# A change to a kernel

A Trainium2 kernel in Tile. Each change is traced through the code before it is run; then its result is given, and at the end why.

## The inputs

The reference program's inputs, by name, type and shape:

~~~text
x: float32 [4, 256, 256]
itok_BxS_13_99985: int32 [4, 256]
ctx_2048: float32 [4, 256, 256]
itok_BxS_0_1023: int32 [4, 256]
mask_BxSx4224_bf0: bool [4, 256, 528]
L0_ffn_gate_w: float32 [256, 768]
L0_ffn_up_w: float32 [256, 768]
L0_ffn_down_w: float32 [768, 256]
L0_ffn_gate_scale: float32 [768]
L0_ffn_up_scale: float32 [768]
L0_ffn_down_scale: float32 [256]
L1_ffn_w1: float32 [704, 256]
L1_ffn_w2: float32 [256, 704]
L1_ffn_w3: float32 [704, 256]
L2_xattn_wq: float32 [256, 256]
L2_xattn_wk: float32 [256, 256]
L2_xattn_wv: float32 [256, 256]
L2_xattn_wo: float32 [256, 256]
L2_ffn_gate_w: float32 [1024, 256]
L2_ffn_gate_b: float32 [1024]
L2_ffn_val_w: float32 [1024, 256]
L2_ffn_val_b: float32 [1024]
L2_ffn_out_w: float32 [256, 1024]
L2_ffn_out_b: float32 [256]
L3_xattn_W_kvc: float32 [256, 64]
L3_xattn_W_dq: float32 [256, 96]
L3_xattn_W_uq: float32 [96, 2048]
L3_xattn_W_qr: float32 [96, 1024]
L3_xattn_W_uk: float32 [64, 2048]
L3_xattn_W_kr: float32 [64, 64]
L3_xattn_W_uv: float32 [64, 2048]
L3_xattn_W_o: float32 [2048, 256]
L3_ffn_gate_w: float32 [256, 64]
L3_ffn_gate_proj_w: float32 [64, 256, 96]
L3_ffn_up_proj_w: float32 [64, 256, 96]
L3_ffn_down_proj_w: float32 [64, 96, 256]
~~~

## The kernel

This version passes the check below. Parts that the changes do not touch are left out, as marked.

~~~python
from contextlib import ExitStack
import numpy as np
import concourse.bacc as bacc
import concourse.bass as bass
import concourse.tile as tile
from concourse import mybir
from concourse._compat import with_exitstack
from concourse.bass_utils import run_bass_kernel_spmd
from concourse.masks import make_identity
F32 = mybir.dt.float32
BF16 = mybir.dt.bfloat16
I32 = mybir.dt.int32
AF = mybir.ActivationFunctionType
ALU = mybir.AluOpType
AX = mybir.AxisListType
P = 128
B, S, D = 4, 256, 256
NTOK = B * S
NT = NTOK // P
CH = 512
NCH = NTOK // CH
TPC = CH // P
LN_EPS = 1e-5
QEPS = 1e-5
ROUND = 1.5 * 2.0**23
# ... lines 26 to 30 left out
H3, HD3, R3, QC3, KVC3, LOOKBACK = 16, 128, 64, 96, 64, 8
NEG = 1e30
E3, I3, K3 = 64, 96, 8
GU_GROUP, DN_GROUP = 4, 8
CAP = 192
RPP = 2 * CAP // P
NROWS = E3 * CAP
NPAIR = NTOK * K3
HW = D + 2
def chunks_of(n):
    return [(i, min(P, n - i)) for i in range(0, n, P)]
@with_exitstack
def model(ctx: ExitStack, tc: tile.TileContext, a: dict, out: bass.AP):
    nc = tc.nc
    PSUM = bass.MemoryType.PSUM
    const = ctx.enter_context(tc.tile_pool(name="const", bufs=1))
    psum = ctx.enter_context(tc.tile_pool(name="psum", bufs=2, space=PSUM))
    small = ctx.enter_context(tc.tile_pool(name="small", bufs=6))
    before_experts = ExitStack()
    stage = before_experts.enter_context(tc.tile_pool(name="stage", bufs=8))
    acts = before_experts.enter_context(tc.tile_pool(name="acts", bufs=2))
    dram = ctx.enter_context(tc.tile_pool(name="dram", bufs=1, space=bass.MemoryType.DRAM))
    def ps_mm(shape, name):
        return psum.tile(shape, F32, tag="mm", name=name, bufs=4)
    def ps_tp(shape, name, dtype=F32):
        return psum.tile(shape, dtype, tag="tp", name=name, bufs=2)
    def ps_acc(shape, name):
        return psum.tile(shape, F32, tag="acc", name=name, bufs=2)
    def staged(parts, cols, name):
        t = stage.tile([P, K3 * HW], F32, tag="stg", name=name)
        return t[:parts, :cols]
    def act2(shape, name, dtype=F32):
        return acts.tile(shape, dtype, tag="act2", name=name, bufs=12)
    def act4(shape, name):
        return acts.tile(shape, F32, tag="act4", name=name, bufs=8)
    def scal(n, name):
        return small.tile([P, n], F32, tag=f"s{n}", name=name)
    xb = [const.tile([P, 2, D], F32, tag=f"x{b}", name=f"x{b}") for b in range(B)]
    def x_t(t):
        return xb[t // 2][:, t % 2, :]
    for b in range(B):
        nc.sync.dma_start(xb[b], a["x"][b].rearrange("(h p) d -> p h d", p=P))
    ctxT = const.tile([P, 2, NTOK], F32, tag="ctxT", name="ctxT")
    nc.scalar.dma_start(ctxT, a["ctxT"].rearrange("(c p) r -> p c r", p=P))
    ids = const.tile([P, 2 * NT], I32, tag="ids", name="ids")
    nc.sync.dma_start(ids, a["ids"])
    ident = const.tile([P, P], F32, tag="ident", name="ident")
    make_identity(nc, ident)
    identb = const.tile([P, P], BF16, tag="identb", name="identb")
    nc.vector.tensor_copy(identb, ident)
    ones = const.tile([P, P], F32, tag="ones", name="ones")
    nc.gpsimd.memset(ones, 1.0)
    mhalf = const.tile([P, 1], F32, tag="mhalf", name="mhalf")
# ... lines 84 to 96 left out
    sc0 = const.tile([P, 12], F32, tag="sc0", name="sc0")
    nc.sync.dma_start(sc0, a["w0_scales"])
    def row_bcast(name, n):
        t = const.tile([P, n], F32, tag=name, name=name)
        nc.sync.dma_start(t, a[name].partition_broadcast(P))
        return t
    dsc0 = row_bcast("w0_dscale", D)
    cx = const.tile([P, NT, D], F32, tag="cx", name="cx")
    nc.sync.dma_start(cx, a["ctx"].rearrange("b (h p) d -> p (b h) d", p=P))
    hs = dram.tile([NROWS, HW], F32, tag="hs", name="hs")
    yd = dram.tile([NPAIR, D], F32, tag="yd", name="yd")
    blank = const.tile([P, HW], F32, tag="blank", name="blank")
# ... lines 109 to 118 left out
    def layernorm(t, pool=None):
        st = small.tile([P, 6], F32, tag="bst", name="bst")
        nc.vector.bn_stats(st, x_t(t))
        mv = scal(2, "mv")
        nc.vector.bn_aggr(mv, st)
        rstd = scal(1, "rstd")
        nc.gpsimd.tensor_scalar(rstd, mv[:, 1:2], LN_EPS, None, ALU.add)
        nc.gpsimd.tensor_tensor(rstd, rstd, mhalf, ALU.pow)
        h = (pool or acts).tile([P, D], F32, tag="h", name="h", bufs=2 if pool else 4)
        nc.vector.tensor_scalar(h, x_t(t), mv[:, 0:1], rstd, ALU.subtract, ALU.mult)
        return h
    def ln_transposed(c):
        hT = act4([P, 2, CH], "hT")
        for k in range(TPC):
            h = layernorm(c * TPC + k)
            tp = ps_tp([P, 2, P], "tp_h")
            for dc in range(2):
                nc.tensor.transpose(tp[:, dc, :], h[:, dc * P : (dc + 1) * P], ident)
            nc.scalar.copy(hT[:, :, k * P : (k + 1) * P], tp)
        return hT
    def add_to_x(t, y):
        nc.vector.tensor_add(x_t(t), y, x_t(t))
    def softmax_rows(e, s, rows, scale):
        nb = scal(rows, "nb")
        nc.vector.tensor_reduce(nb, s, AX.X, ALU.max, negate=True)
        if scale != 1.0:
            nc.gpsimd.tensor_scalar(nb, nb, scale, None, ALU.mult)
        tot = scal(rows, "tot")
        for r in range(rows):
            nc.scalar.activation(
                e[:, r, :], s[:, r, :], AF.Exp, bias=nb[:, r : r + 1], scale=scale,
                accum_out=tot[:, r : r + 1],
            )
        inv = scal(rows, "inv")
        nc.vector.reciprocal(inv, tot)
        for r in range(rows):
            nc.vector.tensor_scalar_mul(e[:, r, :], e[:, r, :], inv[:, r : r + 1])
    def fp8_round(w):
        m = act4(w.shape, "q8")
        nc.vector.tensor_scalar(
            m.bitcast(I32), w.bitcast(I32), 0x7F800000, None, ALU.bitwise_and
        )
        nc.vector.tensor_scalar(m, m, 2.0**-6, 1.5 * 2.0**20, ALU.max, ALU.mult)
        nc.vector.tensor_add(w, w, m)
        nc.vector.tensor_sub(w, w, m)
        nc.vector.tensor_scalar(m, w, 1.1 * 2.0**119, 0.0, ALU.mult, ALU.mult)
        nc.gpsimd.tensor_add(w, w, m)
    def ternary(parts, n_weights, name):
        ab = scal(len(parts), name + "_ab")
        nc.gpsimd.memset(ab, 0.0)
        for k, (w, _) in enumerate(parts):
            nc.vector.tensor_reduce(
                ab[: w.shape[0], k : k + 1], w, AX.X, ALU.add, apply_absolute_value=True
            )
        ps = ps_acc([P, len(parts)], "ps_ab")
        nc.tensor.matmul(ps, ones, ab, start=True, stop=True)
        mean = const.tile([P, 1], F32, tag=name + "_m", name=name + "_m")
        nc.vector.tensor_reduce(mean, ps, AX.X, ALU.add)
        nc.vector.tensor_scalar(mean, mean, 1.0 / n_weights, QEPS, ALU.mult, ALU.max)
        inv = scal(1, name + "_i")
        nc.vector.reciprocal(inv, mean)
        for w, q in parts:
            r = inv[: w.shape[0]]
            nc.vector.tensor_scalar(w, w, r, 1.0, ALU.mult, ALU.min)
            nc.vector.tensor_scalar(w, w, -1.0, ROUND, ALU.max, ALU.add)
            nc.vector.tensor_scalar(q, w, ROUND, None, ALU.subtract)
        return mean
    def quantise(src, n, c_w):
        am = scal(1, "am")
        nc.vector.tensor_reduce(am, src, AX.X, ALU.max, apply_absolute_value=True)
# ... lines 189 to 202 left out
    def transposed_bf16(q, n):
        cs = chunks_of(n)
        tp = ps_tp([P, len(cs), P], "tp_q", BF16)
        qT = act2([P, len(cs), P], "qT", BF16)
        for k, (o, w) in enumerate(cs):
            nc.tensor.transpose(tp[:w, k, :], q[:, o : o + w], identb)
        full = n // P
        nc.scalar.copy(qT[:, :full, :], tp[:, :full, :])
        if n % P:
            nc.scalar.copy(qT[: n % P, full, :], tp[: n % P, full, :])
        return qT
    idf = const.tile([P, 2 * NT], F32, tag="idf", name="idf")
    nc.vector.tensor_copy(idf, ids)
    emask = const.tile([P, E0, NT], F32, tag="emask", name="emask")
# ... lines 217 to 227 left out
    def ctx_rows(dc, b, o, n):
        return ctxT[:, dc, b * S + o : b * S + o + n]
    for c in range(NCH):
        hT = ln_transposed(c)
# ... lines 232 to 275 left out
    for c in range(NCH):
        hT = ln_transposed(c)
# ... lines 278 to 291 left out
        for k in range(TPC):
# ... lines 293 to 298 left out
            ys = acts.tile([P, D], F32, tag="ys", name="ys", bufs=2)
            nc.vector.tensor_mul(ys, y, dsc0)
            nc.gpsimd.tensor_add(x_t(c * TPC + k), ys, x_t(c * TPC + k))
    q1 = [const.tile([P, 2 * I1], BF16, tag=f"q1{k}", name=f"q1{k}") for k in range(2)]
    q12 = const.tile([P, 6 * D], BF16, tag="q12", name="q12")
# ... lines 304 to 375 left out
        for k, (_, w) in enumerate(cs):
# ... lines 377 to 381 left out
    q2 = [const.tile([P, 2 * I2], BF16, tag=f"q2{k}", name=f"q2{k}") for k in range(3)]
    mean2 = [ternary([(st2[k], q2[k])], I2 * D, f"t2{k}") for k in range(3)]
    w3 = {}
    for name, cols in (("w3_kvc", KVC3), ("w3_dq", QC3)):
        w3[name] = const.tile([P, 2, cols], F32, tag=name, name=name)
        nc.sync.dma_start(w3[name], a[name].rearrange("(c p) e -> p c e", p=P))
    for name in ("w3_kr", "w3_krot"):
        w3[name] = const.tile([KVC3, R3], F32, tag=name, name=name)
        nc.sync.dma_start(w3[name], a[name])
    rope = const.tile([P, 2, S], F32, tag="rope", name="rope")
    nc.sync.dma_start(rope[KVC3:, :, :], a["rope"])
    wq3 = staged(QC3, H3 * P, "wq3").rearrange("c (h k) -> c h k", h=H3)
    nc.sync.dma_start(wq3[:, :, KVC3:], a["w3_qr"].rearrange("c (h r) -> c h r", h=H3))
    wrot3 = const.tile([QC3, H3, R3], F32, tag="wrot3", name="wrot3")
    nc.sync.dma_start(wrot3, a["w3_qrot"].rearrange("c (h r) -> c h r", h=H3))
# ... lines 397 to 410 left out
    gate3 = const.tile([P, 2, E3], F32, tag="gate3", name="gate3")
    nc.sync.dma_start(gate3, a["w3_gate"].rearrange("(c p) e -> p c e", p=P))
    for c in range(NCH):
        hT = ln_transposed(c)
# ... lines 415 to 436 left out
        for bb in range(CH // S):
# ... lines 438 to 473 left out
    for t in range(NT):
# ... lines 475 to 500 left out
        ys = acts.tile([P, D], F32, tag="ys", name="ys", bufs=2)
        nc.vector.scalar_tensor_tensor(ys, y, ko, b2o, ALU.mult, ALU.add)
        nc.gpsimd.tensor_add(x_t(t), ys, x_t(t))
    for g in range(2):
        ps = ps_mm([QC3, 8, KVC3], "ps_A")
# ... lines 506 to 509 left out
        nc.vector.tensor_copy(wq3[:, g * 8 : (g + 1) * 8, :KVC3], ps)
    bo3 = staged(P, H3 // 2 * D, "bo3").rearrange("p (h e) -> p h e", h=H3 // 2)
    for hp in range(H3 // 2):
        ps = ps_acc([P, D], "ps_B")
# ... lines 514 to 520 left out
    kcat = const.tile([P, NTOK], F32, tag="kcat", name="kcat")
    kvc = const.tile([P, NT, KVC3], F32, tag="kvc", name="kvc")
    lat, rot = slice(0, KVC3), slice(KVC3, P)
    def rotated(dst, raw, turned):
        parts = []
        for k, src in enumerate((raw, turned)):
            t = act2([P, CH // S, S], "rt")
            nc.vector.tensor_mul(
                t[rot],
                src[rot, :].rearrange("p (b s) -> p b s", s=S),
                rope[rot, k, :].unsqueeze(1).to_broadcast([R3, CH // S, S]),
            )
            parts.append(t)
        nc.gpsimd.tensor_add(dst.rearrange("p (b s) -> p b s", s=S), parts[0][rot], parts[1][rot])
    for c in range(NCH):
        cols = slice(c * CH, (c + 1) * CH)
        ps = ps_mm([P, CH], "ps_kv")
        for dc in range(2):
            nc.tensor.matmul(
                ps[lat, :], w3["w3_kvc"][:, dc, :], ctxT[:, dc, cols], start=dc == 0, stop=dc == 1
            )
        nc.scalar.copy(kcat[lat, cols], ps[lat, :])
        raw, turned = ps_mm([P, CH], "ps_kr"), ps_mm([P, CH], "ps_kt")
        nc.tensor.matmul(raw[rot, :], w3["w3_kr"], kcat[lat, cols], start=True, stop=True)
        nc.tensor.matmul(turned[rot, :], w3["w3_krot"], kcat[lat, cols], start=True, stop=True)
        rotated(kcat[rot, cols], raw, turned)
    for t in range(NT):
        ps = ps_acc([P, KVC3], "ps_kvc")
        for dc in range(2):
            nc.tensor.matmul(
                ps, ctxT[:, dc, t * P : (t + 1) * P], w3["w3_kvc"][:, dc, :],
                start=dc == 0, stop=dc == 1,
            )
        nc.vector.tensor_copy(kvc[:, t, :], ps)
    kpos_i = const.tile([P, S], I32, tag="kpos_i", name="kpos_i")
    nc.gpsimd.iota(kpos_i, pattern=[[1, S]], base=0, channel_multiplier=0)
    kpos = const.tile([P, S], F32, tag="kpos", name="kpos")
    nc.vector.tensor_copy(kpos, kpos_i)
    wmask = staged(P, NT * S, "wmask").rearrange("p (t k) -> p t k", t=NT)
    for t in range(NT):
        d = acts.tile([P, S], F32, tag="ys", name="d", bufs=2)
        nc.vector.tensor_scalar(d, kpos, idf[:, NT + t : NT + t + 1], None, ALU.subtract)
        m = wmask[:, t, :]
        nc.vector.tensor_scalar(m, d, 0.0, None, ALU.is_le)
        nc.vector.scalar_tensor_tensor(m, d, float(-LOOKBACK), m, ALU.is_ge, ALU.mult)
        nc.vector.tensor_scalar(m, m, 1.0, NEG, ALU.subtract, ALU.mult)
    for c in range(NCH):
        hT = ln_transposed(c)
        ps = ps_mm([QC3, CH], "ps_qc")
        for dc in range(2):
            nc.tensor.matmul(
                ps, w3["w3_dq"][:, dc, :], hT[:, dc, :], start=dc == 0, stop=dc == 1
            )
        qc = act2([QC3, CH], "qc")
        nc.scalar.copy(qc, ps)
        uT = [act4([P, 2, CH], "uT") for _ in range(H3 // 4)]
        for hd in range(H3):
            raw, turned = ps_mm([P, CH], "ps_q"), ps_mm([P, CH], "ps_qt")
            nc.tensor.matmul(raw, wq3[:, hd, :], qc, start=True, stop=True)
            nc.tensor.matmul(turned[rot, :], wrot3[:, hd, :], qc, start=True, stop=True)
            qcat = act2([P, CH], "qcat")
            nc.scalar.copy(qcat[lat, :], raw[lat, :])
            rotated(qcat[rot, :], raw, turned)
            ur = slice((hd % 2) * KVC3, (hd % 2 + 1) * KVC3)
            for bb in range(CH // S):
                b, o = c * (CH // S) + bb, bb * S
                s = ps_mm([P, 2, S], "ps_s3")
                for qt in range(2):
                    nc.tensor.matmul(
                        s[:, qt, :], qcat[:, o + qt * P : o + (qt + 1) * P],
                        kcat[:, b * S : (b + 1) * S], start=True, stop=True,
                    )
                e = act2([P, 2, S], "e3")
                nc.vector.scalar_tensor_tensor(
                    e, s, (HD3 + R3) ** -0.5, wmask[:, 2 * b : 2 * b + 2, :], ALU.mult, ALU.add
                )
                softmax_rows(e, e, 2, 1.0)
                tp = ps_tp([P, 2, S], "tp_e3")
                for kc in range(2):
                    for qt in range(2):
                        nc.tensor.transpose(
                            tp[:, kc, qt * P : (qt + 1) * P], e[:, qt, kc * P : (kc + 1) * P], ident
                        )
                eT = act2([P, 2, S], "eT3")
                nc.scalar.copy(eT, tp)
                pu = ps_acc([P, S], "ps_u3")
                for kc in range(2):
                    nc.tensor.matmul(
                        pu[ur, :], kvc[:, 2 * b + kc, :], eT[:, kc, :], start=kc == 0, stop=kc == 1
                    )
                nc.scalar.copy(uT[hd // 4][ur, hd // 2 % 2, o : o + S], pu[ur, :])
        for k in range(TPC):
            y = ps_acc([P, D], "ps_y")
            for hp in range(H3 // 2):
                nc.tensor.matmul(
                    y, uT[hp // 2][:, hp % 2, k * P : (k + 1) * P], bo3[:, hp, :],
                    start=hp == 0, stop=hp == H3 // 2 - 1,
                )
            add_to_x(c * TPC + k, y)
    tri = const.tile([P, P], BF16, tag="tri", name="tri")
# ... lines 621 to 623 left out
        channel_multiplier=-1,
    )
    onesb = const.tile([P, P], BF16, tag="onesb", name="onesb")
    nc.gpsimd.memset(onesb, 1.0)
    first_i = const.tile([P, E3], I32, tag="first_i", name="first_i")
    nc.gpsimd.iota(first_i, pattern=[[-CAP, E3]], base=NROWS, channel_multiplier=0)
    first = const.tile([P, E3], F32, tag="first", name="first")
    nc.vector.tensor_copy(first, first_i)
    sel = const.tile([P, NT, E3], BF16, tag="sel", name="sel")
    rwo = const.tile([P, NT, E3], F32, tag="rwo", name="rwo")
    slots = const.tile([P, NT, K3], I32, tag="slots", name="slots")
    over = const.tile([P, NT], F32, tag="over", name="over")
    puts = []
    for c in range(NCH):
        hT = act4([P, 2, CH], "hT")
        for k in range(TPC):
            t = c * TPC + k
            h = layernorm(t)
            tp = ps_tp([P, 2, P], "tp_h")
            for dc in range(2):
                nc.tensor.transpose(tp[:, dc, :], h[:, dc * P : (dc + 1) * P], ident)
            nc.scalar.copy(hT[:, :, k * P : (k + 1) * P], tp)
            ps = ps_acc([P, E3], "ps_l")
            for dc in range(2):
                nc.tensor.matmul(
                    ps, hT[:, dc, k * P : (k + 1) * P], gate3[:, dc, :],
                    start=dc == 0, stop=dc == 1,
                )
            lg = acts.tile([P, E3], F32, tag="lg", name="lg", bufs=2)
            nc.vector.tensor_copy(lg, ps)
            top = scal(K3, "top")
            nc.vector.max(top, lg)
            rest = acts.tile([P, E3], F32, tag="rest", name="rest", bufs=2)
            nc.vector.match_replace(rest, top, lg, -3.0e38)
            nc.vector.tensor_tensor(sel[:, t, :], rest, lg, ALU.not_equal)
            pos = ps_acc([P, E3], "ps_pos")
            for u in range(t + 1):
                nc.tensor.matmul(
                    pos, onesb if u < t else tri, sel[:, u, :], start=u == 0, stop=u == t
                )
            ok = acts.tile([P, E3], F32, tag="ok", name="ok", bufs=2)
            nc.vector.scalar_tensor_tensor(ok, pos, float(CAP), sel[:, t, :], ALU.is_lt, ALU.mult)
            v = acts.tile([P, E3], F32, tag="v", name="v", bufs=2)
# ... lines 667 to 673 left out
            nb = scal(1, "nb1")
            nc.vector.tensor_scalar(nb, top[:, 0:1], -1.0, None, ALU.mult)
            nc.scalar.activation(lg, lg, AF.Exp, bias=nb)
# ... lines 677 to 682 left out
            nc.vector.tensor_sub(rwo[:, t, :], lg, ok)
            nc.vector.tensor_reduce(over[:, t : t + 1], rwo[:, t, :], AX.X, ALU.max)
            eq = act2([P, K3, E3], "eq")
# ... lines 686 to 690 left out
            hx = staged(P, K3 * HW, "hx").rearrange("p (j d) -> p j d", j=K3)
            nc.gpsimd.iota(
                hx[:, :, D : D + 1].bitcast(I32), pattern=[[1, K3], [0, 1]], base=t * P * K3,
                channel_multiplier=K3,
            )
            nc.scalar.copy(hx[:, :, :D], h.unsqueeze(1).to_broadcast([P, K3, D]))
            nc.vector.tensor_reduce(hx[:, :, D + 1], eq, AX.X, ALU.add)
            for j in range(K3):
                put = nc.gpsimd.indirect_dma_start(
                    out=hs[:, :],
                    out_offset=bass.IndirectOffsetOnAxis(ap=slots[:, t, j : j + 1], axis=0),
                    in_=hx[:, j, :], in_offset=None, bounds_check=NROWS - 1, oob_is_err=False,
# ... lines 703 to 705 left out
                puts.append(put.ins)
    before_experts.close()
    moe = ctx.enter_context(tc.tile_pool(name="moe", bufs=2, reuse_waits="tile"))
    def moe_tile(shape, tag, bufs):
        return moe.tile(shape, F32, tag=tag, name=tag, bufs=bufs)
    backs = []
    for p in range(E3 // 2):
# ... lines 713 to 719 left out
        rows = slice(e * CAP, (e + 2) * CAP)
        hb = moe_tile([P, RPP, HW], "hb", 4)
        ld = nc.sync.dma_start(
            hb.rearrange("p j d -> p (j d)"), hs[rows, :].rearrange("(p j) d -> p (j d)", p=P)
        )
        for put in puts:
            tc.add_manual_dep(
                ld.ins, put.name,
                mybir.DependencyInfo(mybir.DependencyClass.Sync, mybir.DependencyReason.DATA),
                reason="the table is whole",
            )
        hbT = moe_tile([P, 2, RPP, P], "hbT", 2)
        for dc in range(2):
# ... lines 733 to 736 left out
        pg, pu = ps_mm([I3, 2, RPP, P // 2], "ps_g3"), ps_mm([I3, 2, RPP, P // 2], "ps_u3")
        for k, ps in enumerate((pg, pu)):
# ... lines 739 to 775 left out
    ps = ps_acc([P, NT], "ps_over")
    nc.tensor.matmul(ps, ones, over, start=True, stop=True)
    left = scal(1, "left")
    nc.vector.tensor_reduce(left, ps, AX.X, ALU.add)
    left_i = small.tile([P, 1], I32, tag="left_i", name="left_i", bufs=1)
    nc.vector.tensor_scalar(left_i, left, 0.0, None, ALU.is_gt)
    rv = nc.values_load(left_i[0:1, 0:1], min_val=0, max_val=1)
    with tc.If(rv > 0):
        hTs = [moe_tile([P, 2, CH], "hT_left", 2) for _ in range(NCH)]
        for t in range(NT):
            h = layernorm(t, moe)
# ... lines 787 to 813 left out
    for t in range(NT):
        gat = moe_tile([P, K3, D], "gat", 3)
        ld = nc.sync.dma_start(
            gat, yd[t * P * K3 : (t + 1) * P * K3, :].rearrange("(p j) d -> p j d", p=P)
        )
        for back in backs:
            tc.add_manual_dep(
# ... lines 821 to 833 left out
def finish(nc, xb, out):
    for b in range(B):
        nc.sync.dma_start(out[b].rearrange("(h p) d -> p h d", p=P), xb[b])
def rope_tables():
    half = R3 // 2
    inv = (1.0 / np.float32(10000.0) ** (np.arange(half, dtype=np.float32) / np.float32(half)))
    ang = np.arange(S, dtype=np.float32)[None, :] * inv.astype(np.float32)[:, None]
    cos, sin = np.cos(ang), np.sin(ang)
    return np.stack(
        [np.concatenate([cos, cos]), np.concatenate([-sin, sin])], axis=1
    ).astype(np.float32)
def halves_swapped(w, n):
    r, c = w.shape
    return w.reshape(r, c // n, 2, n // 2)[:, :, ::-1].reshape(r, c)
def by_head_transposed(w, n_heads):
    return w.reshape(w.shape[0], n_heads, -1).transpose(2, 1, 0)
def laid_out(i):
    by_tile = lambda v: v.reshape(NT, P).T
    cols = lambda v: v.reshape(-1, P).T
    gu = np.stack([i["L3_ffn_gate_proj_w"], i["L3_ffn_up_proj_w"]])
    arrays = {
# ... lines 855 to 880 left out
        "w3_qr": i["L3_xattn_W_qr"],
        "w3_qrot": halves_swapped(i["L3_xattn_W_qr"], R3),
# ... lines 883 to 892 left out
def kernel(**inputs):
# ... lines 894 to 896 left out
    for name, v in arrays.items():
        in_map[f"in_{name}"] = v
        aps[name] = nc.dram_tensor(
            f"in_{name}", v.shape, mybir.dt.from_np(v.dtype), kind="ExternalInput"
        ).ap()
    out = nc.dram_tensor("out", (B, S, D), F32, kind="ExternalOutput").ap()
# ... lines 903 to 907 left out
~~~

## The check

Each version is built for the chip and then run in the instruction-level simulator with its race detector on. The run must end, and the outputs must be finite and agree with the reference within bounds. A version can fail by a data race, a semaphore race, a deadlock, NaN or inf, wrong values, a read of memory that it has not written, or a refusal by the build. The simulator fills memory that was never written with NaN and refuses most reads of bytes that still belong to an earlier tile. Tile gives a tile its slot at its first write; tiles of one tag take their slots in the order in which the code first writes them, while other ready work may be reordered; a deadlock over slots is found when the kernel is built.

## Change 1, to the kernel above

~~~diff
--- before.py
+++ after.py
@@ -1,4 +1,5 @@
 from contextlib import ExitStack
+from functools import partial
 import numpy as np
 import concourse.bacc as bacc
 import concourse.bass as bass
@@ -31,6 +32,7 @@
 H3, HD3, R3, QC3, KVC3, LOOKBACK = 16, 128, 64, 96, 64, 8
 NEG = 1e30
 E3, I3, K3 = 64, 96, 8
+ORDERED = {mybir.EngineType.PE, mybir.EngineType.DVE, mybir.EngineType.Activation}
 GU_GROUP, DN_GROUP = 4, 8
 CAP = 192
 RPP = 2 * CAP // P
@@ -48,7 +50,8 @@
     small = ctx.enter_context(tc.tile_pool(name="small", bufs=6))
     before_experts = ExitStack()
     stage = before_experts.enter_context(tc.tile_pool(name="stage", bufs=8))
-    acts = before_experts.enter_context(tc.tile_pool(name="acts", bufs=2))
+    before_attention = before_experts.enter_context(ExitStack())
+    acts = before_attention.enter_context(tc.tile_pool(name="acts", bufs=2))
     dram = ctx.enter_context(tc.tile_pool(name="dram", bufs=1, space=bass.MemoryType.DRAM))
     def ps_mm(shape, name):
         return psum.tile(shape, F32, tag="mm", name=name, bufs=4)
@@ -116,7 +119,7 @@
         hs[:, :].rearrange("(p j) d -> p j d", p=P),
         blank.unsqueeze(1).to_broadcast([P, NROWS // P, HW]),
     )
-    def layernorm(t, pool=None):
+    def layernorm(t, pool=None, bufs=4):
         st = small.tile([P, 6], F32, tag="bst", name="bst")
         nc.vector.bn_stats(st, x_t(t))
         mv = scal(2, "mv")
@@ -124,7 +127,7 @@
         rstd = scal(1, "rstd")
         nc.gpsimd.tensor_scalar(rstd, mv[:, 1:2], LN_EPS, None, ALU.add)
         nc.gpsimd.tensor_tensor(rstd, rstd, mhalf, ALU.pow)
-        h = (pool or acts).tile([P, D], F32, tag="h", name="h", bufs=2 if pool else 4)
+        h = (pool or acts).tile([P, D], F32, tag="h", name="h", bufs=bufs)
         nc.vector.tensor_scalar(h, x_t(t), mv[:, 0:1], rstd, ALU.subtract, ALU.mult)
         return h
     def ln_transposed(c):
@@ -382,18 +385,24 @@
     q2 = [const.tile([P, 2 * I2], BF16, tag=f"q2{k}", name=f"q2{k}") for k in range(3)]
     mean2 = [ternary([(st2[k], q2[k])], I2 * D, f"t2{k}") for k in range(3)]
     w3 = {}
-    for name, cols in (("w3_kvc", KVC3), ("w3_dq", QC3)):
-        w3[name] = const.tile([P, 2, cols], F32, tag=name, name=name)
-        nc.sync.dma_start(w3[name], a[name].rearrange("(c p) e -> p c e", p=P))
+    w3["w3_dq"] = const.tile([P, 2, QC3], F32, tag="w3_dq", name="w3_dq")
+    nc.sync.dma_start(w3["w3_dq"], a["w3_dq"].rearrange("(c p) e -> p c e", p=P))
+    w3["w3_kvc"] = const.tile([P, 2, 2, KVC3], F32, tag="w3_kvc", name="w3_kvc")
+    for i in range(2):
+        nc.sync.dma_start(
+            w3["w3_kvc"][:, :, i, :], a["w3_kvc"].rearrange("(c p) e -> p c e", p=P)
+        )
     for name in ("w3_kr", "w3_krot"):
-        w3[name] = const.tile([KVC3, R3], F32, tag=name, name=name)
-        nc.sync.dma_start(w3[name], a[name])
+        w3[name] = const.tile([KVC3, 2, R3], F32, tag=name, name=name)
+        for i in range(2):
+            nc.sync.dma_start(w3[name][:, i, :], a[name])
     rope = const.tile([P, 2, S], F32, tag="rope", name="rope")
-    nc.sync.dma_start(rope[KVC3:, :, :], a["rope"])
-    wq3 = staged(QC3, H3 * P, "wq3").rearrange("c (h k) -> c h k", h=H3)
-    nc.sync.dma_start(wq3[:, :, KVC3:], a["w3_qr"].rearrange("c (h r) -> c h r", h=H3))
-    wrot3 = const.tile([QC3, H3, R3], F32, tag="wrot3", name="wrot3")
-    nc.sync.dma_start(wrot3, a["w3_qrot"].rearrange("c (h r) -> c h r", h=H3))
+    for i in range(2):
+        nc.sync.dma_start(rope[i * R3 : (i + 1) * R3, :, :], a["rope"])
+    wq3 = staged(QC3, 2 * H3 * R3, "wq3").rearrange("c (k h) -> c k h", k=2)
+    nc.sync.dma_start(wq3[:, 1, :], a["w3_qr"])
+    wrot3 = const.tile([QC3, H3 * R3], F32, tag="wrot3", name="wrot3")
+    nc.sync.dma_start(wrot3, a["w3_qrot"])
     uqT = staged(P, H3 * QC3, "w3_uqT").rearrange("p (h c) -> p h c", h=H3)
     nc.sync.dma_start(uqT, a["w3_uqT"])
     kv_st = staged(P, 2 * H3 * KVC3, "w3_ukvT")
@@ -507,7 +516,7 @@
             nc.tensor.matmul(
                 ps[:, k, :], uqT[:, g * 8 + k, :], ukT[:, g * 8 + k, :], start=True, stop=True
             )
-        nc.vector.tensor_copy(wq3[:, g * 8 : (g + 1) * 8, :KVC3], ps)
+        nc.vector.tensor_copy(wq3[:, 0, g * CH : (g + 1) * CH], ps)
     bo3 = staged(P, H3 // 2 * D, "bo3").rearrange("p (h e) -> p h e", h=H3 // 2)
     for hp in range(H3 // 2):
         ps = ps_acc([P, D], "ps_B")
@@ -518,105 +527,68 @@
                 start=True, stop=True,
             )
         nc.scalar.copy(bo3[:, hp, :], ps)
-    kcat = const.tile([P, NTOK], F32, tag="kcat", name="kcat")
-    kvc = const.tile([P, NT, KVC3], F32, tag="kvc", name="kvc")
-    lat, rot = slice(0, KVC3), slice(KVC3, P)
-    def rotated(dst, raw, turned):
-        parts = []
-        for k, src in enumerate((raw, turned)):
-            t = act2([P, CH // S, S], "rt")
-            nc.vector.tensor_mul(
-                t[rot],
-                src[rot, :].rearrange("p (b s) -> p b s", s=S),
-                rope[rot, k, :].unsqueeze(1).to_broadcast([R3, CH // S, S]),
-            )
-            parts.append(t)
-        nc.gpsimd.tensor_add(dst.rearrange("p (b s) -> p b s", s=S), parts[0][rot], parts[1][rot])
+    keys3 = staged(P, 2 * NTOK, "keys3").rearrange("p (i s) -> p i s", i=2)
+    kvc = const.tile([P, NT, KVC3 + 1], F32, tag="kvc", name="kvc")
+    lower, upper = slice(0, KVC3), slice(KVC3, P)
+    def latent(dst, ps):
+        nc.scalar.copy(dst[lower, 0], ps[lower])
+        nc.scalar.copy(dst[upper, 1], ps[upper])
+    def turn(ps, k, pool, tag, bufs):
+        t = pool.tile([P, 2, S], F32, tag=tag, name="rt", bufs=bufs)
+        nc.vector.tensor_mul(t, ps, rope[:, k, :].unsqueeze(1).to_broadcast([P, 2, S]))
+        return t
+    def rotated(dst, parts):
+        nc.gpsimd.tensor_add(dst[lower, 1], parts[0][lower], parts[1][lower])
+        nc.gpsimd.tensor_add(dst[upper, 0], parts[0][upper], parts[1][upper])
     for c in range(NCH):
         cols = slice(c * CH, (c + 1) * CH)
         ps = ps_mm([P, CH], "ps_kv")
         for dc in range(2):
             nc.tensor.matmul(
-                ps[lat, :], w3["w3_kvc"][:, dc, :], ctxT[:, dc, cols], start=dc == 0, stop=dc == 1
-            )
-        nc.scalar.copy(kcat[lat, cols], ps[lat, :])
-        raw, turned = ps_mm([P, CH], "ps_kr"), ps_mm([P, CH], "ps_kt")
-        nc.tensor.matmul(raw[rot, :], w3["w3_kr"], kcat[lat, cols], start=True, stop=True)
-        nc.tensor.matmul(turned[rot, :], w3["w3_krot"], kcat[lat, cols], start=True, stop=True)
-        rotated(kcat[rot, cols], raw, turned)
+                ps, w3["w3_kvc"][:, dc].rearrange("p i e -> p (i e)"), ctxT[:, dc, cols],
+                start=dc == 0, stop=dc == 1,
+            )
+        latent(keys3[:, :, cols], ps)
+        raw, turned = ps_mm([P, 2, S], "ps_kr"), ps_mm([P, 2, S], "ps_kt")
+        for ps, w in ((raw, w3["w3_kr"]), (turned, w3["w3_krot"])):
+            nc.tensor.matmul(
+                ps, w.rearrange("p i e -> p (i e)"), keys3[lower, 0, cols], start=True, stop=True
+            )
+        rotated(
+            keys3[:, :, cols].rearrange("p i (b s) -> p i b s", b=2),
+            [turn(ps, k, acts, "act2", 12) for k, ps in enumerate((raw, turned))],
+        )
     for t in range(NT):
         ps = ps_acc([P, KVC3], "ps_kvc")
         for dc in range(2):
             nc.tensor.matmul(
-                ps, ctxT[:, dc, t * P : (t + 1) * P], w3["w3_kvc"][:, dc, :],
+                ps, ctxT[:, dc, t * P : (t + 1) * P], w3["w3_kvc"][:, dc, 0, :],
                 start=dc == 0, stop=dc == 1,
             )
-        nc.vector.tensor_copy(kvc[:, t, :], ps)
+        nc.vector.tensor_copy(kvc[:, t, :KVC3], ps)
+    nc.gpsimd.memset(kvc[:, :, KVC3 :], 1.0)
     kpos_i = const.tile([P, S], I32, tag="kpos_i", name="kpos_i")
     nc.gpsimd.iota(kpos_i, pattern=[[1, S]], base=0, channel_multiplier=0)
     kpos = const.tile([P, S], F32, tag="kpos", name="kpos")
     nc.vector.tensor_copy(kpos, kpos_i)
-    wmask = staged(P, NT * S, "wmask").rearrange("p (t k) -> p t k", t=NT)
+    seg = idf[:, NT:]
+    wmask = const.tile([P, NT, S], BF16, tag="wmask", name="wmask")
     for t in range(NT):
         d = acts.tile([P, S], F32, tag="ys", name="d", bufs=2)
-        nc.vector.tensor_scalar(d, kpos, idf[:, NT + t : NT + t + 1], None, ALU.subtract)
-        m = wmask[:, t, :]
+        nc.vector.tensor_scalar(d, kpos, seg[:, t : t + 1], None, ALU.subtract)
+        m = act2([P, S], "m3")
         nc.vector.tensor_scalar(m, d, 0.0, None, ALU.is_le)
         nc.vector.scalar_tensor_tensor(m, d, float(-LOOKBACK), m, ALU.is_ge, ALU.mult)
-        nc.vector.tensor_scalar(m, m, 1.0, NEG, ALU.subtract, ALU.mult)
-    for c in range(NCH):
-        hT = ln_transposed(c)
-        ps = ps_mm([QC3, CH], "ps_qc")
-        for dc in range(2):
-            nc.tensor.matmul(
-                ps, w3["w3_dq"][:, dc, :], hT[:, dc, :], start=dc == 0, stop=dc == 1
-            )
-        qc = act2([QC3, CH], "qc")
-        nc.scalar.copy(qc, ps)
-        uT = [act4([P, 2, CH], "uT") for _ in range(H3 // 4)]
-        for hd in range(H3):
-            raw, turned = ps_mm([P, CH], "ps_q"), ps_mm([P, CH], "ps_qt")
-            nc.tensor.matmul(raw, wq3[:, hd, :], qc, start=True, stop=True)
-            nc.tensor.matmul(turned[rot, :], wrot3[:, hd, :], qc, start=True, stop=True)
-            qcat = act2([P, CH], "qcat")
-            nc.scalar.copy(qcat[lat, :], raw[lat, :])
-            rotated(qcat[rot, :], raw, turned)
-            ur = slice((hd % 2) * KVC3, (hd % 2 + 1) * KVC3)
-            for bb in range(CH // S):
-                b, o = c * (CH // S) + bb, bb * S
-                s = ps_mm([P, 2, S], "ps_s3")
-                for qt in range(2):
-                    nc.tensor.matmul(
-                        s[:, qt, :], qcat[:, o + qt * P : o + (qt + 1) * P],
-                        kcat[:, b * S : (b + 1) * S], start=True, stop=True,
-                    )
-                e = act2([P, 2, S], "e3")
-                nc.vector.scalar_tensor_tensor(
-                    e, s, (HD3 + R3) ** -0.5, wmask[:, 2 * b : 2 * b + 2, :], ALU.mult, ALU.add
-                )
-                softmax_rows(e, e, 2, 1.0)
-                tp = ps_tp([P, 2, S], "tp_e3")
-                for kc in range(2):
-                    for qt in range(2):
-                        nc.tensor.transpose(
-                            tp[:, kc, qt * P : (qt + 1) * P], e[:, qt, kc * P : (kc + 1) * P], ident
-                        )
-                eT = act2([P, 2, S], "eT3")
-                nc.scalar.copy(eT, tp)
-                pu = ps_acc([P, S], "ps_u3")
-                for kc in range(2):
-                    nc.tensor.matmul(
-                        pu[ur, :], kvc[:, 2 * b + kc, :], eT[:, kc, :], start=kc == 0, stop=kc == 1
-                    )
-                nc.scalar.copy(uT[hd // 4][ur, hd // 2 % 2, o : o + S], pu[ur, :])
-        for k in range(TPC):
-            y = ps_acc([P, D], "ps_y")
-            for hp in range(H3 // 2):
-                nc.tensor.matmul(
-                    y, uT[hp // 2][:, hp % 2, k * P : (k + 1) * P], bo3[:, hp, :],
-                    start=hp == 0, stop=hp == H3 // 2 - 1,
-                )
-            add_to_x(c * TPC + k, y)
+        nc.vector.tensor_scalar(wmask[:, t, :], m, 1.0, NEG, ALU.subtract, ALU.mult)
+    far, below = scal(NT, "far"), scal(NT, "below0")
+    nc.vector.tensor_scalar(below, seg, 0.0, None, ALU.is_lt)
+    nc.vector.scalar_tensor_tensor(far, seg, float(P - 1), below, ALU.is_gt, ALU.add)
+    ps = ps_acc([P, NT], "ps_far")
+    nc.tensor.matmul(ps, ones, far, start=True, stop=True)
+    n_far = scal(1, "n_far")
+    nc.vector.tensor_reduce(n_far, ps, AX.X, ALU.add)
+    far_i = small.tile([P, 1], I32, tag="far_i", name="far_i", bufs=1)
+    nc.vector.tensor_scalar(far_i, n_far, 0.0, None, ALU.is_gt)
     tri = const.tile([P, P], BF16, tag="tri", name="tri")
     nc.gpsimd.memset(tri, 1.0)
     nc.gpsimd.affine_select(
@@ -633,37 +605,177 @@
     rwo = const.tile([P, NT, E3], F32, tag="rwo", name="rwo")
     slots = const.tile([P, NT, K3], I32, tag="slots", name="slots")
     over = const.tile([P, NT], F32, tag="over", name="over")
-    puts = []
-    for c in range(NCH):
-        hT = act4([P, 2, CH], "hT")
-        for k in range(TPC):
-            t = c * TPC + k
-            h = layernorm(t)
-            tp = ps_tp([P, 2, P], "tp_h")
-            for dc in range(2):
-                nc.tensor.transpose(tp[:, dc, :], h[:, dc * P : (dc + 1) * P], ident)
-            nc.scalar.copy(hT[:, :, k * P : (k + 1) * P], tp)
-            ps = ps_acc([P, E3], "ps_l")
+    before_attention.close()
+    att = before_experts.enter_context(tc.tile_pool(name="att", bufs=2))
+    def att_tile(shape, tag, bufs=2):
+        return att.tile(shape, F32, tag=tag, name=tag, bufs=bufs)
+    class Queries:
+        def __init__(self, b):
+            self.b = b
+        def norm(self):
+            self.h = [layernorm(2 * self.b + k, att, 3) for k in range(2)]
+        def transpose(self):
+            self.hT = att_tile([P, 2, S], "hT")
+            for k, h in enumerate(self.h):
+                nc.scalar.copy(self.hT[:, :, k * P : (k + 1) * P], transposed(h))
+        def down(self):
+            ps = ps_mm([QC3, S], "ps_qc")
             for dc in range(2):
                 nc.tensor.matmul(
-                    ps, hT[:, dc, k * P : (k + 1) * P], gate3[:, dc, :],
-                    start=dc == 0, stop=dc == 1,
-                )
-            lg = acts.tile([P, E3], F32, tag="lg", name="lg", bufs=2)
-            nc.vector.tensor_copy(lg, ps)
+                    ps, w3["w3_dq"][:, dc, :], self.hT[:, dc, :], start=dc == 0, stop=dc == 1
+                )
+            self.qc = att_tile([QC3, S], "qc")
+            nc.scalar.copy(self.qc, ps)
+        def product(self, w, g, name):
+            ps = ps_mm([P, 2, S], name)
+            for k in range(2):
+                hp = 2 * g + k
+                nc.tensor.matmul(
+                    ps[:, k, :], w[:, hp * P : (hp + 1) * P], self.qc, start=True, stop=True
+                )
+            return ps
+        def first(self, g):
+            self.lat, self.raw = self.product(wq3[:, 0], g, "ps_ql"), self.product(wq3[:, 1], g, "ps_qr")
+        def first_out(self, g):
+            if g == 0:
+                self.q = [
+                    staged(P, H3 // 2 * S, f"q{i}").rearrange("p (h s) -> p h s", h=H3 // 2)
+                    for i in range(2)
+                ]
+            for i, r in enumerate((lower, upper)):
+                nc.scalar.copy(self.q[i][r, 2 * g : 2 * g + 2, :], self.lat[r])
+            self.parts = [turn(self.raw, 0, att, "rt", 4)]
+        def second(self, g):
+            self.turned = self.product(wrot3, g, "ps_qt")
+        def second_out(self, g):
+            self.parts.append(turn(self.turned, 1, att, "rt", 4))
+            for i, r in ((1, lower), (0, upper)):
+                nc.gpsimd.tensor_add(
+                    self.q[i][r, 2 * g : 2 * g + 2, :], self.parts[0][r], self.parts[1][r]
+                )
+    def transposed(h):
+        tp = ps_tp([P, 2, P], "tp_h")
+        for dc in range(2):
+            nc.tensor.transpose(tp[:, dc, :], h[:, dc * P : (dc + 1) * P], ident)
+        return tp
+    class Unit:
+        def __init__(self, nk, t, first, n, tail):
+            self.nk, self.t, self.first, self.n, self.tail = nk, t, first, n, tail
+        def scores(self, queries):
+            q = slice(self.t % 2 * P, (self.t % 2 + 1) * P)
+            b, n = self.t // 2, self.nk * P
+            self.s = ps_mm([P, self.n, n], "ps_s3")
+            nc.tensor.matmul(
+                self.s, identb, wmask[:, self.t, :n].unsqueeze(1).to_broadcast([P, self.n, n]),
+                start=True, stop=False,
+            )
+            for k in range(self.n):
+                hd = self.first + k
+                nc.tensor.matmul(
+                    self.s[:, k, :], queries.q[hd % 2][:, hd // 2, q],
+                    keys3[:, hd % 2, b * S : b * S + n], start=False, stop=k == self.n - 1,
+                )
+        def shift(self):
+            shape = [P, self.n, self.nk * P]
+            nm = scal(self.n, "nm")
+            nc.vector.tensor_reduce(nm, self.s, AX.X, ALU.max, negate=True)
+            self.e = att_tile(shape, "e3", 4)
+            nc.vector.tensor_tensor(self.e, self.s, nm.unsqueeze(2).to_broadcast(shape), ALU.add)
+        def exp(self):
+            nc.scalar.activation(self.e, self.e, AF.Exp, scale=(HD3 + R3) ** -0.5)
+        def transpose(self):
+            self.tp = ps_tp([P, self.n, self.nk, P], "tp_e3")
+            for k in range(self.n):
+                for kc in range(self.nk):
+                    nc.tensor.transpose(
+                        self.tp[:, k, kc, :], self.e[:, k, kc * P : (kc + 1) * P], ident
+                    )
+        def evict(self):
+            self.eT = att_tile([P, self.n, self.nk, P], "eT3", 3)
+            nc.scalar.copy(self.eT, self.tp)
+        def values(self):
+            self.u = ps_acc([P, self.n, KVC3 + 1], "ps_u3")
+            for k in range(self.n):
+                for kc in range(self.nk):
+                    nc.tensor.matmul(
+                        self.u[:, k, :], self.eT[:, k, kc, :], kvc[:, self.t // 2 * 2 + kc, :],
+                        start=kc == 0, stop=kc == self.nk - 1,
+                    )
+        def divide(self):
+            if self.first == 0:
+                self.tail.ut = att_tile([P, H3, KVC3], "ut")
+            inv = scal(self.n, "inv3")
+            nc.vector.reciprocal(inv, self.u[:, :, KVC3])
+            nc.vector.tensor_tensor(
+                self.tail.ut[:, self.first : self.first + self.n, :], self.u[:, :, :KVC3],
+                inv.unsqueeze(2).to_broadcast([P, self.n, KVC3]), ALU.mult,
+            )
+    class Tail:
+        def __init__(self, t):
+            self.t = t
+        def transpose(self):
+            self.tp = []
+            for g in range(2):
+                tp = ps_mm([P, 4, P], "tp_u3")
+                for k in range(4):
+                    hp = 4 * g + k
+                    nc.tensor.transpose(
+                        tp[:, k, :],
+                        self.ut[:, 2 * hp : 2 * hp + 2, :].rearrange("p h e -> p (h e)"), ident,
+                    )
+                self.tp.append(tp)
+        def evict(self):
+            self.uT = att_tile([P, H3 // 2, P], "uT")
+            for g, tp in enumerate(self.tp):
+                nc.scalar.copy(self.uT[:, 4 * g : 4 * g + 4, :], tp)
+        def out(self):
+            self.y = ps_mm([P, D], "ps_y")
+            for hp in range(H3 // 2):
+                nc.tensor.matmul(
+                    self.y, self.uT[:, hp, :], bo3[:, hp, :], start=hp == 0, stop=hp == H3 // 2 - 1
+                )
+        def add(self):
+            add_to_x(self.t, self.y)
+            self.h = layernorm(self.t, att, 3)
+        def rows(self):
+            self.hx = att_tile([P, K3, HW], "hx", 1)
+            nc.gpsimd.iota(
+                self.hx[:, :, D : D + 1].bitcast(I32), pattern=[[1, K3], [0, 1]],
+                base=self.t * P * K3, channel_multiplier=K3,
+            )
+            nc.scalar.copy(self.hx[:, :, :D], self.h.unsqueeze(1).to_broadcast([P, K3, D]))
+        def turn(self):
+            self.hT = att_tile([P, 2, P], "hTr")
+            nc.scalar.copy(self.hT, transposed(self.h))
+        def logits(self):
+            self.l = ps_mm([P, E3], "ps_l")
+            for dc in range(2):
+                nc.tensor.matmul(
+                    self.l, self.hT[:, dc, :], gate3[:, dc, :], start=dc == 0, stop=dc == 1
+                )
+        def choose(self):
+            lg = self.lg = att_tile([P, E3], "lg")
+            nc.vector.tensor_copy(lg, self.l)
             top = scal(K3, "top")
             nc.vector.max(top, lg)
-            rest = acts.tile([P, E3], F32, tag="rest", name="rest", bufs=2)
+            rest = att_tile([P, E3], "rest")
             nc.vector.match_replace(rest, top, lg, -3.0e38)
-            nc.vector.tensor_tensor(sel[:, t, :], rest, lg, ALU.not_equal)
-            pos = ps_acc([P, E3], "ps_pos")
-            for u in range(t + 1):
+            nc.vector.tensor_tensor(sel[:, self.t, :], rest, lg, ALU.not_equal)
+            nb = scal(1, "nb1")
+            nc.vector.tensor_scalar(nb, top[:, 0:1], -1.0, None, ALU.mult)
+            nc.scalar.activation(lg, lg, AF.Exp, bias=nb)
+        def count(self):
+            self.pos = ps_mm([P, E3], "ps_pos")
+            for u in range(self.t + 1):
                 nc.tensor.matmul(
-                    pos, onesb if u < t else tri, sel[:, u, :], start=u == 0, stop=u == t
-                )
-            ok = acts.tile([P, E3], F32, tag="ok", name="ok", bufs=2)
+                    self.pos, onesb if u < self.t else tri, sel[:, u, :],
+                    start=u == 0, stop=u == self.t,
+                )
+        def put(self):
+            t, lg, pos = self.t, self.lg, self.pos
+            ok = att_tile([P, E3], "ok")
             nc.vector.scalar_tensor_tensor(ok, pos, float(CAP), sel[:, t, :], ALU.is_lt, ALU.mult)
-            v = acts.tile([P, E3], F32, tag="v", name="v", bufs=2)
+            v = att_tile([P, E3], "v")
             nc.vector.tensor_sub(v, first, pos)
             nc.vector.tensor_mul(v, v, ok)
             v8 = scal(K3, "v8")
@@ -671,39 +783,90 @@
             nc.vector.tensor_scalar(
                 slots[:, t, :], v8, -1.0, float(NROWS), ALU.mult, ALU.add
             )
-            nb = scal(1, "nb1")
-            nc.vector.tensor_scalar(nb, top[:, 0:1], -1.0, None, ALU.mult)
-            nc.scalar.activation(lg, lg, AF.Exp, bias=nb)
             nc.vector.tensor_mul(lg, lg, sel[:, t, :])
             tot = scal(1, "tot1")
             nc.vector.tensor_reduce(tot, lg, AX.X, ALU.add)
             nc.vector.reciprocal(tot, tot)
             nc.vector.tensor_scalar_mul(lg, lg, tot)
             nc.vector.tensor_mul(ok, lg, ok)
-            nc.vector.tensor_sub(rwo[:, t, :], lg, ok)
-            nc.vector.tensor_reduce(over[:, t : t + 1], rwo[:, t, :], AX.X, ALU.max)
-            eq = act2([P, K3, E3], "eq")
+            eq = att_tile([P, K3, E3], "eq")
             nc.vector.tensor_tensor(
                 eq, v.unsqueeze(1).to_broadcast([P, K3, E3]),
                 v8.unsqueeze(2).to_broadcast([P, K3, E3]), ALU.is_equal,
             )
             nc.vector.tensor_mul(eq, eq, ok.unsqueeze(1).to_broadcast([P, K3, E3]))
-            hx = staged(P, K3 * HW, "hx").rearrange("p (j d) -> p j d", j=K3)
-            nc.gpsimd.iota(
-                hx[:, :, D : D + 1].bitcast(I32), pattern=[[1, K3], [0, 1]], base=t * P * K3,
-                channel_multiplier=K3,
-            )
-            nc.scalar.copy(hx[:, :, :D], h.unsqueeze(1).to_broadcast([P, K3, D]))
-            nc.vector.tensor_reduce(hx[:, :, D + 1], eq, AX.X, ALU.add)
+            nc.vector.tensor_reduce(self.hx[:, :, D + 1], eq, AX.X, ALU.add)
+            nc.vector.tensor_sub(rwo[:, t, :], lg, ok)
+            nc.vector.tensor_reduce(over[:, t : t + 1], rwo[:, t, :], AX.X, ALU.max)
             for j in range(K3):
                 put = nc.gpsimd.indirect_dma_start(
                     out=hs[:, :],
                     out_offset=bass.IndirectOffsetOnAxis(ap=slots[:, t, j : j + 1], axis=0),
-                    in_=hx[:, j, :], in_offset=None, bounds_check=NROWS - 1, oob_is_err=False,
+                    in_=self.hx[:, j, :], in_offset=None, bounds_check=NROWS - 1, oob_is_err=False,
                 )
                 tc.declare_no_dep(put.ins, group="put", reason="distinct rows")
                 tc.add_to_no_dep_group("put", put.ins)
-                puts.append(put.ins)
+    def attend(nk, queries):
+        n = 4 // nk
+        upt = H3 // n
+        todo = {}
+        def at(step, slot, f, *args):
+            todo.setdefault((step, slot), []).append(partial(f, *args))
+        for t in range(NT):
+            if t % 2 == 0:
+                b = t // 2
+                if b:
+                    queries = Queries(b)
+                    z = 2 * (b - 1) * upt
+                    at(z - 3, 50, queries.norm)
+                    at(z - 2, 50, queries.transpose)
+                    at(z - 1, 50, queries.down)
+                    for g in range(4):
+                        s = z + g // 2 * upt + g % 2 * upt // 4
+                        at(s, 46, queries.first, g)
+                        at(s, 56, queries.first_out, g)
+                        at(s, 65, queries.second, g)
+                        at(s + 1, 9, queries.second_out, g)
+            tail = Tail(t)
+            for g in range(upt):
+                u = Unit(nk, t, g * n, n, tail)
+                s = t * upt + g
+                at(s - 1, 30, u.scores, queries)
+                at(s, 20, u.shift)
+                at(s, 25, u.exp)
+                at(s + 1, 10, u.transpose)
+                at(s + 1, 15, u.evict)
+                at(s + 1, 40, u.values)
+                at(s + 2, 5, u.divide)
+            s = (t + 1) * upt
+            at(s + 2, 50, tail.transpose)
+            at(s + 2, 55, tail.evict)
+            at(s + 3, 50, tail.out)
+            at(s + 4, 8, tail.add)
+            at(s + 5, 35, tail.turn)
+            at(s + 5, 60, tail.rows)
+            at(s + 6, 35, tail.logits)
+            at(s + 6, 50, tail.choose)
+            at(s + 7, 35, tail.count)
+            at(s + 7, 50, tail.put)
+        with tc.manual_schedule(engines=ORDERED):
+            for key in sorted(todo):
+                for f in todo[key]:
+                    f()
+    queries = Queries(0)
+    queries.norm()
+    queries.transpose()
+    queries.down()
+    for g in range(4):
+        queries.first(g)
+        queries.first_out(g)
+        queries.second(g)
+        queries.second_out(g)
+    rv = nc.values_load(far_i[0:1, 0:1], min_val=0, max_val=1)
+    with tc.If(rv == 0) as cmp:
+        attend(1, queries)
+    with cmp.Else():
+        attend(2, queries)
     before_experts.close()
     moe = ctx.enter_context(tc.tile_pool(name="moe", bufs=2, reuse_waits="tile"))
     def moe_tile(shape, tag, bufs):
@@ -719,15 +882,9 @@
             nc.sync.dma_start(gu, a["w3_gu"][:, e : e + GU_GROUP, :, :])
         rows = slice(e * CAP, (e + 2) * CAP)
         hb = moe_tile([P, RPP, HW], "hb", 4)
-        ld = nc.sync.dma_start(
+        nc.sync.dma_start(
             hb.rearrange("p j d -> p (j d)"), hs[rows, :].rearrange("(p j) d -> p (j d)", p=P)
         )
-        for put in puts:
-            tc.add_manual_dep(
-                ld.ins, put.name,
-                mybir.DependencyInfo(mybir.DependencyClass.Sync, mybir.DependencyReason.DATA),
-                reason="the table is whole",
-            )
         hbT = moe_tile([P, 2, RPP, P], "hbT", 2)
         for dc in range(2):
             tp = ps_tp([P, RPP, P], "tp_hb")
@@ -783,7 +940,7 @@
     with tc.If(rv > 0):
         hTs = [moe_tile([P, 2, CH], "hT_left", 2) for _ in range(NCH)]
         for t in range(NT):
-            h = layernorm(t, moe)
+            h = layernorm(t, moe, 1)
             tp = ps_tp([P, 2, P], "tp_h")
             for dc in range(2):
                 nc.tensor.transpose(tp[:, dc, :], h[:, dc * P : (dc + 1) * P], ident)
@@ -878,8 +1035,8 @@
         "w3_dq": i["L3_xattn_W_dq"],
         "w3_kr": i["L3_xattn_W_kr"],
         "w3_krot": halves_swapped(i["L3_xattn_W_kr"], R3),
-        "w3_qr": i["L3_xattn_W_qr"],
-        "w3_qrot": halves_swapped(i["L3_xattn_W_qr"], R3),
+        "w3_qr": halves_swapped(i["L3_xattn_W_qr"], 2 * R3),
+        "w3_qrot": halves_swapped(halves_swapped(i["L3_xattn_W_qr"], R3), 2 * R3),
         "w3_uqT": by_head_transposed(i["L3_xattn_W_uq"], H3),
         "w3_ukT": by_head_transposed(i["L3_xattn_W_uk"], H3),
         "w3_uvT": by_head_transposed(i["L3_xattn_W_uv"], H3),
~~~

### Trace

1. Inventory, in diff order.
- `ORDERED` is PE, DVE and Activation. `acts` moves into the nested stack `before_attention`; `layernorm` gains `bufs`.
- `w3_kvc`, `w3_kr`, `w3_krot` and `rope` are loaded twice. `wq3` becomes [96,2,1024], `wrot3` becomes [96,1024].
- `keys3` (tag `stg`) replaces `kcat`. `kvc` gains a ones column. `wmask` becomes a bf16 const.
- `far_i` picks between `attend(1)` and `attend(2)` in an If/Else.
- Pool `att` replaces `acts`: h 3, hT 2, qc 2, rt 4, e3 4, eT3 3, ut 2, uT 2, hx 1, hTr/lg/rest/ok/v/eq 2.
- `Unit`, `Tail` and the `Queries` that `attend` makes run under `manual_schedule`.
- The manual dependencies of the `hb` load on `puts` go. Host weights are swapped in pairs.

2. Head layout. `lat` of pair hp puts the even head in partitions 0-63 and the odd head in 64-127. They go to `q[0][lower]` and `q[1][upper]`. `halves_swapped(..., 2 * R3)` puts the odd head's rotary part low and the even head's high; `second_out` writes `(1, lower), (0, upper)`. Keys match: `dst[lower, 0]` and `dst[upper, 1]` are latent, `dst[lower, 1]` and `dst[upper, 0]` rotary. Contraction over 128 rows pairs like with like. Closed.

3. Is every byte of `rope`, `w3_kr` and `keys3` written before its read? `rope[i * R3 : (i + 1) * R3]` covers 0-127. `latent` fills two quarters of each 512 columns, `rotated` the other two; `w3_kr` reads only `keys3[lower, 0, cols]`, already latent. The `kvc` column 64 comes from `memset(kvc[:, :, KVC3 :], 1.0)`. Closed.

4. Score bank. [P,4,128] or [P,2,256] fp32 is exactly 2048 bytes. The mask matmul has `start=True` over the whole bank; the others have `start=False`. The Trainium skill's PSUM page says a matmul without first_mm adds where the bit is set, so every head adds to the mask. `values` closes one group before the next starts; a later start clears bits, not data. Its size is 4*65*4 = 1040 bytes. Closed.

5. Softmax values. Masked entries are near -1e30; subtracting the maximum and scaling gives exp 0. For nk=1, seg in 0..127 always leaves key seg allowed. Values below 0 or above 127 raise `far`, and nk=2 then gives the old uniform row. The sum comes from the ones column and `divide` uses its reciprocal. Closed.

6. Output layout. `ut[:, 2*hp:2*hp+2, :]` transposed puts the even head in rows 0-63 and the odd in 64-127, as the old `ur` did against `bo3[:, hp, :]`. Closed.

7. Operands. DVE reads one PSUM input in `turn`, `shift`, `divide`, `put`. GpSimd adds SBUF `parts` into SBUF `q` and `keys3`. `tensor_copy(wq3[:, 0, ...], ps)` joins [96,512] with [96,8,64], and the `raw` matmul joins [P,2,S] with 512 columns; counts are equal. Whether the builder demands equal shapes is not printed, so this stays a small risk.

8. SBUF. `att` is 3072+4096+2048+8192+8192+6144+8192+8192+8256+2048+3072+4096 = 67600 bytes. `acts` had at least 24576 (act2) + 32768 (act4) + 4096 + 2048 + 3072 = 66560 plus tags left out. Growth is about 1 KiB at most. `wmask` at 4096 replaces the const `kcat` at 4096. No total can be formed; growth is small.

9. `att` slots. At nk=1 a tail's h lives from (s+4,8) to (s+5,60), and `norm` adds two at slot 50: three, equal to bufs. The next `ut` starts at ((t+1)*upt+2, 5), before the transpose at 50: two, equal to bufs. `hx` ends at +7, the next starts at +9. Enough.

10. `mm`, nk=1, four slots. Step 0: scores 1, first +2, first_out back to 1, second +1. Step 2: scores, logits, then choose (queued earlier, tail t-1) before the transpose: 3. Step 3: scores, pos, then put, out, down: 3. Fits.

11. `mm`, nk=2, upt=8. For b=2, z=16: first for g=1 is at (18,46), first_out at (18,56). Tail t=1 has s=16, so its transpose is at (18,50) and evict at (18,55). Live: the score tile of (18,30), `lat`, `raw`, then two `tp_u3`: five for four slots. Does anything free one? `lat` is freed by ScalarE copies ordered behind the evict, which needs the second `tp_u3`. `raw` is freed by DVE's `turn`, which has no DVE work of the transpose ahead of it. If the order is held only per engine, the fifth tile gets `raw`'s slot; a single order over all three engines would stick here. Step 26 repeats it with t=2.

12. `stg`, eight slots. Live on entering the If: `wq3`, `bo3`, `keys3` and two q of `Queries(0)`, five. The b=1 q is first written at (0,56): seven. The b=2 q is first written at (8,56) for nk=1, while b=1's q is still read by scores up to step 14: nine wanted if b=0's q still holds its slots.

13. May b=0's q be released after its last If read at step 6? `with cmp.Else(): attend(2, queries)` reads the same q. A release depends on all accessors of the tile, and some are in the Else. Then one slot is free, and the second b=2 q tile waits on a release that stands behind the If's own end. b=1's q cannot help: its scores after step 8 follow `first_out` in PE's manual order through `second` and `ps_q` slots. Only separate slot accounting per branch (3+2+2 = 7) would let this build, and no printed line sets that up.

14. The `hb` load now rests on ordinary tracking of `hs`. The puts are excused only from each other (`declare_no_dep`, group "put"). If the tracker kept only the last put, the load could race; the DMA page says DMAs need the completion semaphore to be ordered. The printed code does not show the tracker dropping members, and the If's end stands between. Possible, second rank.

15. Weighing. Arithmetic, layouts and `att` slots hold. The `stg` count of nine against eight is met at build time in the first branch, and the nk=2 count of five against four adds to it; both precede any race on `hs`. The forecast is a slot deadlock, with doubt over how releases in branches are counted.

Verdict before the run: it deadlocks (chance of passing: 42 in 100).

### Result

The version deadlocked.

~~~text
DeadlockException: Deadlock detected!
Tile hx_4529 (needed by I-4530, InstIota from kernel.py::742) is waiting for a slot of tag 'hx' (without tag= or offset=, a tile's tag is its name) of pool 'att' (bufs=1); all of that tag's slots are held by hx_4273.
Tile q1_4220 (needed by I-4222, InstTensorCopy from kernel.py::646) is waiting for a slot of tag 'stg' of pool 'stage' (bufs=8); all of that tag's slots are held by bo3_3526, keys3_3559, q0_3742, q0_3878, q0_4219, q1_3743, q1_3879, wq3_2371.
If the tiles on a line above must be live at the same time, raise bufs= for their tag or give some of them another tag.
  line 1060, in kernel: with tile.TileContext(nc) as tc:
~~~

## Trying a fix

Steps 12 and 13 found this: nine `stg` tiles for `bufs=8`. The holders are `wq3`, `bo3`, `keys3` and three pairs short of one tile; `q1_4220` is b=2's second. `q0_3742` and `q1_3743` stay held for the Else. Each branch must build its own `Queries(0)`, which needs no larger pool. The `hx` line only follows the stall.

~~~diff
--- before.py
+++ after.py
@@ -807,5 +807,14 @@
                 tc.declare_no_dep(put.ins, group="put", reason="distinct rows")
                 tc.add_to_no_dep_group("put", put.ins)
-    def attend(nk, queries):
+    def attend(nk):
+        queries = Queries(0)
+        queries.norm()
+        queries.transpose()
+        queries.down()
+        for g in range(4):
+            queries.first(g)
+            queries.first_out(g)
+            queries.second(g)
+            queries.second_out(g)
         n = 4 // nk
         upt = H3 // n
@@ -854,18 +863,9 @@
                 for f in todo[key]:
                     f()
-    queries = Queries(0)
-    queries.norm()
-    queries.transpose()
-    queries.down()
-    for g in range(4):
-        queries.first(g)
-        queries.first_out(g)
-        queries.second(g)
-        queries.second_out(g)
     rv = nc.values_load(far_i[0:1, 0:1], min_val=0, max_val=1)
     with tc.If(rv == 0) as cmp:
-        attend(1, queries)
+        attend(1)
     with cmp.Else():
-        attend(2, queries)
+        attend(2)
     before_experts.close()
     moe = ctx.enter_context(tc.tile_pool(name="moe", bufs=2, reuse_waits="tile"))
~~~

With all readers and writers of a q pair in one branch, b=0's pair can go after the scores of step 6, before b=2's first write at step 8. The peak is three fixed tiles and two pairs, seven of eight. No space is added. The remaining risks are the five `mm` tiles of the nk=2 branch, which fit only if the manual order holds per engine, and the tracking of `hs`, both hidden so far by the earlier deadlock. Chance of passing: 74 in 100.

The patched version passed the check.

The run confirms the cure, though not on a chip: batch 0's pair is written and read within one branch. The patch gives up batch 0's overlap with work outside the If. The cause's "must build its own" is too strong: nine slots would also meet the count, if space allows, which was not tried. The forecast's two risks did not show.

## Why change 1 failed

The deciding rule is the language's: a tile's release depends on all its accessors, and an If is scheduled as a discrete unit, so a tile written before the If and read inside it holds its slot until the If ends. Before the change the attention ran in straight line, with no branch: `qcat` came from twelve `act2` slots, and each tile's readers followed it within its own head.

On a chip. The build stops while the instructions are being ordered, so no program exists and nothing reaches a chip.

The trace in hindsight. The forecast of a deadlock was right, and by the right cause: steps 12 and 13 decided it.

Step 8 is false in "67600 bytes": its terms add to 65600, and `lg`, `rest`, `ok`, `v` take 2048, not 3072, so `att` is 64576. The same slip gives "66560" for 65536. "Growth is about 1 KiB at most" holds as a bound but rests on the wrong sum: on the listed tags `att` is 960 bytes smaller.

Step 15 is false in "the nk=2 count of five against four adds to it": the message names no `mm` tile, and the patched version keeps that schedule and passes. Of the two orders in step 11, this bears out the one held per engine.

Step 5 is too wide in "nk=2 then gives the old uniform row": a value just above 127 still has allowed keys among the 256, and only a row with no allowed key is uniform.

Step 13 names the wrong path in "through `second` and `ps_q` slots": at (8,65) the score tile, `lat` and `raw` leave a fourth `mm` slot for `second`. The scores from step 10 on are held because ScalarE's `evict` at (9,15) stands behind the blocked copy and PE's `values` at (9,40) needs it; the conclusion stands.

The operand-shape doubt of step 7 and the `hs` race of step 14 are settled for the check: both places stand unchanged in the patched version. Step 13's doubt about slot accounting per branch is settled too, by the deadlock.

To carry over. When a tile is written before an If and still has an accessor in the Else, whether or not the first branch reads it too, count it as holding its slot throughout the first branch, and add every tile of its tag that the branch needs live at once before comparing with `bufs`.
